# A change to a kernel

A Trainium2 kernel in raw Bass. Each change is traced through the code before it is run; then its result is given, and at the end why.

## The inputs

From the reference program:

~~~python
kernel_name = 'mk_audio_tower_d1_tok_audfeat768_r4_c40f69'
~~~

The reference program's inputs, by name, type and shape:

~~~text
x: float32 [64, 256, 192]
L0_tok_Wq: float32 [8, 16]
L0_tok_bq: float32 [8]
L0_tok_Wkv: float32 [16, 16]
L0_tok_bkv: float32 [8]
L0_attn_Wq: float32 [192, 768]
L0_attn_Wk: float32 [192, 192]
L0_attn_Wv: float32 [192, 192]
L0_attn_Wo: float32 [768, 192]
L0_ffn_in_weight: float32 [768, 192]
L0_ffn_in_bias: float32 [768]
L0_ffn_out_weight: float32 [768, 192]
~~~

## The kernel

This version passes the check below. Parts that the changes do not touch are left out, as marked.

~~~python
from contextlib import ExitStack
import numpy as np
import concourse.bass as bass
from concourse import mybir
ALU = mybir.AluOpType
ACT = mybir.ActivationFunctionType
F32 = mybir.dt.float32
F32R = mybir.dt.float32r
BF16 = mybir.dt.bfloat16
AX_X = mybir.AxisListType.X
P = 128
D = 192
D2 = D - P
DP = 2 * P
T = 16
T2 = T // 2
NH, NKV, HD = 12, 3, 64
REP = NH // NKV
DQ, DKV = NH * HD, NKV * HD
BANKW = 384
HALF = HD // 2
HID = 768
NM = HID // P
# ... lines 24 to 29 stand in the diff
    fr = np.outer(np.arange(P, dtype=np.float32), inv).astype(np.float32)
    cos, sin = np.cos(fr).astype(np.float32), np.sin(fr).astype(np.float32)
    row = np.arange(P)
    token = (row + P // 2) % P
    blk = (token[:, None] // T2 == row[None, :] // T2)
    return {
# ... lines 36 to 47 stand in the diff
        def sb(name, shape, dt=F32):
            return ctx.enter_context(nc.sbuf_tensor(name, shape, dt))
        def sem(name):
            return ctx.enter_context(nc.semaphore(name))
        RING = [ctx.enter_context(nc.psum_tensor(f"ring{a}", [P, 1536], F32)) for a in range(2)]
# ... lines 53 to 61 stand in the diff
        bias_sc = sb("bias_sc", [P, 1])
        w_raw1, w_raw2 = sb("w_raw1", [P, 1152]), sb("w_raw2", [P, 1152])
        WH1, WL1, W2S = (sb(n, [P, 1152], F32R) for n in ("WH1", "WL1", "W2S"))
        wo_sb = sb("wo_sb", [P, NM, D])
        win_raw = sb("win_raw", [P, 2 * HID])
        FH1, FL1, F2S = (sb(n, [P, HID], F32R) for n in ("FH1", "FL1", "F2S"))
        b_hid, wout_sb = sb("b_hid", [P, NM]), sb("wout_sb", [P, NM, D])
        x_sb = sb("x_sb", [P, 2, 2, D])
        x2_sb = sb("x2_sb", [P, 2, 2 * D2])
# ... lines 71 to 103 stand in the diff
            sem(n) for n in ("ln1_st", "ln1_mv", "ln1_ve", "ln1_rs", "xn_out"))
        h_kept = sem("h_kept")
# ... lines 106 to 117 stand in the diff
        hT_mm, HH_out, HL_out = sem("hT_mm"), sem("HH_out"), sem("HL_out")
        hid_mm = sem("hid_mm")
        gelu_out = sem("gelu_out")
        ffn_mm, res_out, stored = sem("ffn_mm"), sem("res_out"), sem("stored")
        x_dram = x.rearrange("s (i r) d -> s r i d", i=2)
        block = ctx.enter_context(nc.Block())
        def need(eng, s, value):
            if not isinstance(value, int) or value > 0:
                eng.wait_ge(s, value)
        def wait_apart(eng, passed, *waits):
            for s, v in waits:
                need(eng, s, v)
            eng.sem_inc(passed, 1)
# ... lines 131 to 139 left out
        def _(sp):
            for dst, src in ((wrep[:].rearrange("p j s -> p (j s)"), w_tok), (blk[:], c_blk), (bias_rows[:], b_tok),
                             (bqk_row[:, 0:P], bq_row)):
                sp.dma_start(dst, src).then_inc(s_w1, 16)
            def step(p, att, tok, ffn):
                if tok:
                    n = p + 1
                    need(sp, h_mm, n)
                    for a in range(2):
                        rows = x_dram[bass.ds(2 * n + a, 1)].rearrange("o r i d -> (o r) i d")
                        sp.dma_start(x_sb[:, :, a, :], rows).then_inc(x_loaded, 16)
                        sp.dma_start(x2_sb[:, :, a * D2:(a + 1) * D2], rows[:, :, P:D]).then_inc(x_loaded, 16)
                if ffn:
                    n = p - 1
                    sp.wait_ge(res_out, n + 1)
                    for k in range(2):
# ... lines 156 to 162 stand in the diff
            with sp.Fori(2, NP - 1) as p:
                step(p, True, True, True)
            step(NP - 1, True, False, True)
# ... lines 166 to 168 left out
        def _(act):
            act.wait_ge(x_loaded, 64)
            for dst, src in ((w_raw1, w_att1), (w_raw2, w_att2)):
                act.dma_start(dst[:], src).then_inc(s_w2, 16)
            for dst, src in ((win_raw[:, 0:HID], w_in1), (win_raw[:, HID:2 * HID], w_in2), (b_hid[:], b_in),
                             (wo_sb[:], wo.rearrange("(m r) d -> r m d", r=P)),
                             (wout_sb[:], w_out.rearrange("(m r) d -> r m d", r=P))):
                act.dma_start(dst, src).then_inc(s_w3, 16)
            act.wait_ge(s_w2, 16 * 2)
            nc.scalar.copy(WH1[:], w_raw1[:]).then_inc(s_hi, 1)
            nc.scalar.copy(W2S[:], w_raw2[:]).then_inc(s_hi, 1)
            def step(p, att, tok, ffn):
                n = p + 1
# ... lines 182 to 233 stand in the diff
                    if isinstance(p, int) and p == -1:
                        act.wait_ge(s_scaled, 4)
                    for i, bank in enumerate((B6, B7)):
                        act.wait_ge(s_masked, 2 * n + i + 1)
                        for k, (dst, bias) in enumerate(((t_v, bias_rows[:, 1:2]), (t_q, bias_sc[:]))):
                            r0 = (i ^ k) * (P // 2)
                            rows = slice(r0, r0 + P // 2)
# ... lines 241 to 258 stand in the diff
                    if isinstance(p, int) and p == -1:
                        act.wait_ge(s_w3, 16 * 5)
                        nc.scalar.copy(FH1[:], win_raw[:, 0:HID]).then_inc(s_hi, 1)
                        nc.scalar.copy(F2S[:], win_raw[:, HID:2 * HID]).then_inc(s_hi, 1)
            run(act, step)
        @block.gpsimd
# ... lines 265 to 275 stand in the diff
                    wait_apart(pool, pool_passed, (ln2_mv, done))
                    nc.gpsimd.tensor_scalar(ve2[:, a:a + 1], mv2[:, a, 1:2], EPS, None, ALU.add).then_inc(ln2_ve, 1)
                    pool.wait_ge(ln2_ve, done)
                    nc.gpsimd.tensor_tensor(rs2[:, a:a + 1], ve2[:, a:a + 1], half_neg[:, 0:1],
                                            ALU.pow).then_inc(ln2_rs, 1)
                if ffn:
# ... lines 282 to 288 stand in the diff
                                c = slice(b * BANKW, (b + 1) * BANKW)
# ... lines 290 to 304 stand in the diff
                    nc.gpsimd.tensor_tensor(rs1[:], ve1[:], half_neg[:], ALU.pow).then_inc(ln1_rs, 1)
                if att:
                    rstd2(2 * p + 1, 0)
            run(pool, step)
        @block.vector
        def _(dve):
            dve.wait_ge(s_w1, 16 * 4)
            nc.vector.tensor_scalar(wrep[:, 0, :], wrep[:, 0, :], TOK_SCALE, None, ALU.mult).then_inc(s_scaled, 1)
            nc.vector.tensor_scalar(bias_sc[:], bias_rows[:, 0:1], TOK_SCALE, None, ALU.mult).then_inc(s_scaled, 1)
            nc.vector.tensor_scalar(bqk_row[:, 0:P], bqk_row[:, 0:P], TOK_SCALE, None, ALU.mult).then_inc(s_scaled, 1)
            nc.vector.memset(bqk_row[:, P:DP], 0.0).then_inc(s_scaled, 1)
            dve.wait_ge(s_scaled, 4)
            blk_v = blk[:].rearrange("p (b s) -> p b s", s=T2)
            for j, dst in ((0, bd_qk[:, 0:P // 2]), (1, bd_qk[:, P // 2:P]),
                           (2, bd_vqv[:, 0]), (0, bd_vqv[:, 1]), (2, bd_vqv[:, 2])):
                nc.vector.tensor_tensor(dst.rearrange("p (b s) -> p b s", s=T2), blk_v,
                                        wrep[:, j:j + 1, :].broadcast_to([P, 8, T2]), ALU.mult).then_inc(s_bd, 1)
            def attention_lo():
                dve.wait_ge(s_hi, 2)
                nc.vector.tensor_tensor(WL1[:], w_raw1[:], WH1[:].bitcast(F32), ALU.subtract).then_inc(s_lo, 1)
                nc.vector.tensor_tensor(W2S[D2:P, :], w_raw2[D2:P, :], W2S[D2:P, :].bitcast(F32),
                                        ALU.subtract).then_inc(s_lo, 1)
            def ffn_lo():
                dve.wait_ge(s_hi, 4)
# ... lines 329 to 337 stand in the diff
                nc.vector.bn_aggr(mv[:, a, :], st[:, a, :]).then_inc(s_mv, 1)
            def normalise(src, mean_var, rs, dst, a):
                nc.vector.tensor_scalar(dst[:, a, 0:D], src[:, a, :], mean_var[:, a, 0:1], rs[:, a:a + 1],
                                        ALU.subtract, ALU.mult)
                return nc.vector.tensor_scalar(dst[:, a, D:DP], src[:, a, P:D], mean_var[:, a, 0:1], rs[:, a:a + 1],
                                               ALU.subtract, ALU.mult)
            def step(p, att, tok, ffn):
# ... lines 345 to 358 stand in the diff
                                                src.rearrange("p (h t d) -> p h t d", t=2, d=HALF)[:, :, ::-1, :],
# ... lines 360 to 401 stand in the diff
                if att:
                    rotate(0, (0, 1))
                if ffn:
# ... lines 405 to 410 left out
                if ffn:
                    dve.wait_ge(HH_out, p)
                    nc.vector.tensor_tensor(HL[:].rearrange("p c a t -> p (c a t)"), B6[:],
                                            HH[:].rearrange("p c a t -> p (c a t)").bitcast(F32),
                                            ALU.subtract).then_inc(HL_out, 1)
# ... lines 416 to 451 stand in the diff
                    dve.wait_ge(t_exp, 2 * n + 2)
                    nc.vector.reciprocal(t_rs[:], t_sum[:]).then_inc(t_rcp, 1)
                    dve.wait_ge(t_rcp, n + 1)
                    for a in range(2):
                        nc.vector.tensor_scalar(t_a[:, a, :], t_e[:, a, :], t_rs[:, a:a + 1], None,
# ... lines 457 to 465 stand in the diff
                    nc.vector.tensor_tensor(h_next[:], B6[:, 0:2 * D].rearrange("p (a d) -> p a d", a=2), t_q[:],
                                            ALU.add).then_inc(h_out, 1)
# ... lines 468 to 476 stand in the diff
                    dve.wait_ge(ln1_rs, n + 1)
# ... lines 478 to 485 stand in the diff
                                            ALU.add).then_inc(h2_out, 1)
                if att:
                    dve.wait_ge(h_kept, p + 1)
# ... lines 489 to 491 left out
                if tok:
                    dve.wait_ge(XH_out, n + 1)
                    nc.vector.tensor_tensor(XL[:].rearrange("p a c -> p (a c)"), B7[:],
                                            XH[:].rearrange("p a c -> p (a c)").bitcast(F32),
                                            ALU.subtract).then_inc(XL_out, 1)
# ... lines 497 to 503 left out
        def _(pe):
            def group(out_ap, terms):
                for i, (lhsT, rhs) in enumerate(terms):
                    last = nc.tensor.matmul(out_ap, lhsT, rhs, start=(i == 0), stop=(i == len(terms) - 1))
                return last
            def step(p, att, tok, ffn):
                n = p + 1
                first = {-1: "tok", 0: "att", 1: "ffn"}.get(p) if isinstance(p, int) else None
                toks_done = NP if isinstance(p, int) and p == NP else p + 1
                def qkv(a, banks=range(3)):
                    need(pe, h2_out, 2 * (p - 1) + a + 1)
                    x1h, x2h, x1l, x2l = XH[:, a, 0:P], XH[:, a, P:DP], XL[:, a, 0:P], XL[:, a, P:DP]
                    for b in banks:
                        c = slice(b * BANKW, (b + 1) * BANKW)
                        group(RING[a][:, 512 * b:512 * b + BANKW],
# ... lines 519 to 533 stand in the diff
                            pe.wait_ge(gelu_out, 6 * (p - 1) + (4 if m == 0 else 6))
# ... lines 535 to 588 stand in the diff
                        if j == 0:
                            pe.wait_ge(XL_out, toks_done)
                        if j == 2:
                            pe.wait_ge(gelu_out, 6 * (p - 1) + 2)
                        for m in (2 * j, 2 * j + 1):
                            c = slice(m * P, (m + 1) * P)
                            h1h, h2h = (HH[:, k].rearrange("p a t -> p (a t)") for k in range(2))
                            h1l, h2l = (HL[:, k].rearrange("p a t -> p (a t)") for k in range(2))
                            for i, (w, h) in enumerate(((FH1, h1h), (FL1, h1h), (F2S, h2h), (FH1, h1l), (F2S, h2l))):
                                if m == 0 and i == 3:
                                    pe.wait_ge(HL_out, p)
                                last = nc.tensor.matmul(bank[:, (m % 2) * DP:(m % 2 + 1) * DP], w[:, c], h,
                                                        start=(i == 0), stop=(i == 4))
                        last.then_inc(hid_mm, 1)
                qk_columns = (slice(1, 3), slice(0, 4, 3))
                def tok_qk_rest():
# ... lines 605 to 607 left out
                    for i in range(2):
                        dst = B7[:, 0:DP].rearrange("p (b c) -> p b c", b=4)[:, qk_columns[i]]
                        nc.tensor.matmul(dst, x2_sb[:, i], bd_qk[:], start=True, stop=True)
                def tok_qk():
                    need(pe, res_out, n - 1)
                    for i in range(2):
                        for a in range(2):
                            dst = B6[:, a * DP:(a + 1) * DP].rearrange("p (b c) -> p b c", b=4)[:, qk_columns[i]]
# ... lines 616 to 622 stand in the diff
                    for a, bank in enumerate((B6, B7)):
                        own = slice(a * D2, (a + 1) * D2)
                        last = group(bank[:, 2 * D:2 * D + P], (
                            (qkT1[:, a, 0:P], qkT1[:, a, P:DP]), (qkT2[own, 0:P], qkT2[own, P:DP])))
                    last.then_inc(s_mm, 1)
# ... lines 628 to 634 stand in the diff
                    last.then_inc(aT_mm, 1)
                def tok_h():
                    pe.wait_ge(aT_out, n + 1)
                    for a in range(2):
                        last = nc.tensor.matmul(B6[:, a * D:(a + 1) * D], t_aT[:, a, :], t_v[:, a, :],
                                                start=True, stop=True)
                    last.then_inc(h_mm, 1)
                def x_turned():
                    for a in range(2):
                        pe.wait_ge(xn_out, 2 * n + a + 1)
                        nc.tensor.transpose(B7[:, a * DP:a * DP + P], xn[:, a, 0:P], ident[:])
                        last = nc.tensor.transpose(B7[:, a * DP + P:(a + 1) * DP], xn[:, a, P:DP], ident[:])
                    last.then_inc(xT_mm, 1)
                def hn_turned():
                    pe.wait_ge(hn_out, 2 * p)
                    pe.wait_ge(h_out, toks_done)
                    for c in range(2):
                        for a in range(2):
                            last = nc.tensor.transpose(B6[:, (2 * c + a) * P:(2 * c + a + 1) * P],
                                                       hn[:, a, c * P:(c + 1) * P], ident[:])
                    last.then_inc(hT_mm, 1)
                def output(a):
                    if first == "att":
                        pe.wait_ge(s_w3, 16 * 5)
                    for t in range(6):
                        if t % 4 == 0:
                            pe.wait_ge(OT_out, 4 * p + 2 * a + t // 4 + 1)
                        last = nc.tensor.matmul(RING[a][:, 1024:1024 + D], OT[:, a, t * P:(t + 1) * P], wo_sb[:, t, :],
                                                start=(t == 0), stop=(t == 5))
                    last.then_inc(y_mm, 1)
                if first == "tok":
                    pe.wait_ge(s_bd, 5)
                if first == "att":
                    pe.wait_ge(s_lo, 2)
                if first == "ffn":
                    pe.wait_ge(s_lo, 4)
# ... lines 671 to 675 left out
                if ffn:
# ... lines 677 to 679 left out
                if att:
                    qk_turned(0)
                if ffn:
# ... lines 683 to 728 stand in the diff
        "w_tok": np.tile(np.concatenate([tok_Wq.T, tok_Wkv.T], axis=1), (P // T, 1)),
# ... lines 730 to 736 stand in the diff
    }
_INS = ["x", "L0_tok_Wq", "L0_tok_bq", "L0_tok_Wkv", "L0_tok_bkv", "L0_attn_Wq", "L0_attn_Wk", "L0_attn_Wv",
        "L0_attn_Wo", "L0_ffn_in_weight", "L0_ffn_in_bias", "L0_ffn_out_weight"]
# ... lines 740 to 755 left out
~~~

## The check

Each version is built for the chip and then run in the instruction-level simulator with its race detector on. The run must end, and the outputs must be finite and agree with the reference within bounds. A version can fail by a data race, a semaphore race, a deadlock, NaN or inf, wrong values, a read of memory that it has not written, or a refusal by the build. The simulator fills memory that was never written with NaN and refuses most reads of bytes that still belong to an earlier tile.

## Change 1, to the kernel above

~~~diff
--- before.py
+++ after.py
@@ -24,6 +24,10 @@
 SCALE = float(np.float32((HD * 4 / 12) ** -0.5))
 TOK_SCALE = float(np.float32(1.0) / np.sqrt(np.float32(D)))
 EPS = 1e-5
+HEADS = (0, 4, 1, 5, 2, 6, 3, 7, 8, 10, 9, 11)
+SLOT = {h: h if h < 8 else (8, 9, 10, 11)[h - 8] for h in range(NH)}
+SCORE_ORDER = (0, 4, 1, 5, 8, 6, 9, 7, 2, 10, 3, 11)
+BANK_ENDS = (7, 3, 11)
 NEG = -1e30
 def const_tables():
     inv = (1.0 / np.power(np.float32(10000.0), np.arange(0, HD, 2, dtype=np.float32) / np.float32(HD))).astype(np.float32)
@@ -36,12 +40,13 @@
         "ident": np.eye(P, dtype=np.float32),
         "rope_c": np.concatenate([cos, cos], 1)[token],
         "rope_s": np.concatenate([sin, -sin], 1)[token],
+        "rope_qc": (np.concatenate([cos, cos], 1)[token] * np.float32(SCALE)).astype(np.float32),
+        "rope_qs": (np.concatenate([sin, -sin], 1)[token] * np.float32(SCALE)).astype(np.float32),
         "score_mask": np.where(blk, 0.0, NEG).astype(np.float32),
         "block_ones": (row[:, None] // T == np.arange(P // 2)[None, :] // T2).astype(np.float32),
-        "head_sel": np.repeat(np.eye(NH, dtype=np.float32), P, axis=1),
     }
 def program(nc, x, w_tok, b_tok, bq_row, w_att1, w_att2, wo, w_in1, w_in2, b_in, w_out,
-            c_ident, c_rope_c, c_rope_s, c_mask, c_blk, c_sel, out):
+            c_ident, c_rope_c, c_rope_s, c_rope_qc, c_rope_qs, c_mask, c_blk, out):
     NSEQ = x.shape[0]
     NP = NSEQ // 2
     with ExitStack() as ctx:
@@ -53,9 +58,9 @@
         B6 = ctx.enter_context(nc.psum_tensor("bank6", [P, 512], F32))
         B7 = ctx.enter_context(nc.psum_tensor("bank7", [P, 512], F32))
         ident, rope_c, rope_s = sb("ident", [P, P]), sb("rope_c", [P, HD]), sb("rope_s", [P, HD])
+        rope_qc, rope_qs = sb("rope_qc", [P, HD]), sb("rope_qs", [P, HD])
         smask, blk = sb("smask", [P, P]), sb("blk", [P, P // 2])
-        sel_f, sel = sb("sel_f", [NH, NH * P]), sb("sel", [P, NH * P], BF16)
-        half_neg, warm = sb("half_neg", [P, 2]), sb("warm", [P, 1])
+        half_neg, neg_one, warm = sb("half_neg", [P, 2]), sb("neg_one", [P, REP]), sb("warm", [P, 1])
         wrep = sb("wrep", [P, 3, T2])
         bd_qk, bd_vqv = sb("bd_qk", [P, P]), sb("bd_vqv", [P, 3, P // 2])
         bqk_row, bias_rows = sb("bqk_row", [P, DP]), sb("bias_rows", [P, 2])
@@ -71,33 +76,29 @@
         qkT1, qkT2 = sb("qkT1", [P, 2, DP]), sb("qkT2", [P, DP])
         t_q = sb("t_q", [P, 2, D])
         t_s, t_e, t_a, t_aT = (sb(n, [P, 2, P]) for n in ("t_s", "t_e", "t_a", "t_aT"))
-        t_max, t_neg, t_sum, t_rs = (sb(n, [P, 2]) for n in ("t_max", "t_neg", "t_sum", "t_rs"))
+        t_neg, t_sum, t_rs = (sb(n, [P, 2]) for n in ("t_neg", "t_sum", "t_rs"))
         t_v, h_next, h_cur = (sb(n, [P, 2, D]) for n in ("t_v", "h_next", "h_cur"))
         st1, mv1, ve1, rs1 = sb("st1", [P, 2, 6]), sb("mv1", [P, 2, 2]), sb("ve1", [P, 2]), sb("rs1", [P, 2])
         xn = sb("xn", [P, 2, DP])
         XH, XL = sb("XH", [P, 2, DP], F32R), sb("XL", [P, 2, DP], F32R)
         rot_c, rot_s = sb("rot_c", [P, 2, DQ + DKV]), sb("rot_s", [P, 2, DQ + DKV])
-        q_tok, k_tok = sb("q_tok", [P, 2, DQ]), sb("k_tok", [P, 2, NKV, 2, HD])
-        QH = sb("QH", [P, 2, DQ], F32R)
-        QX = sb("QX", [P, 2, 2, DQ], F32R)
-        KD = sb("KD", [P, 2, NKV, P], F32R)
-        KH, KL = sb("KH", [P, 2, NKV, 2 * P], F32R), sb("KL", [P, 2, NKV, 2 * P], F32R)
-        m_q, negmT = sb("m_q", [P, 2, NH]), sb("negmT", [P, 2, P], BF16)
-        E = sb("E", [P, 2, NKV, 512])
-        v1 = sb("v1", [P, 2, NKV, HD + 1])
-        rden, O_sb, OT = sb("rden", [P, 2, 2, 6]), sb("O_sb", [P, 2, DQ]), sb("OT", [P, 2, DQ])
+        q_tok, k_tok = sb("q_tok", [P, 2, DQ]), sb("k_tok", [P, 2, DP])
+        qkT = sb("qkT", [P, 2, DQ + DP])
+        m_neg, e_sum, e_rcp = (sb(n, [P, 2, NH]) for n in ("m_neg", "e_sum", "e_rcp"))
+        E, ET = sb("E", [P, 2, NH * P]), sb("ET", [P, 2, NH * P])
+        v_tok, OT = sb("v_tok", [P, 2, DKV]), sb("OT", [P, 2, DQ])
         h2 = sb("h2", [P, 2, D])
         st2, mv2, ve2, rs2 = sb("st2", [P, 2, 6]), sb("mv2", [P, 2, 2]), sb("ve2", [P, 2]), sb("rs2", [P, 2])
         hn = sb("hn", [P, 2, DP])
         HH, HL = sb("HH", [P, 2, 2, P], F32R), sb("HL", [P, 2, 2, P], F32R)
         G, out_sb = sb("G", [P, NM, 2 * P]), sb("out_sb", [P, 2, D])
         s_const, s_w1, s_w2, s_w3 = sem("s_const"), sem("s_w1"), sem("s_w2"), sem("s_w3")
-        s_scaled, s_bd, s_hi, s_lo, s_zero, s_sel, s_warm = (
-            sem(n) for n in ("s_scaled", "s_bd", "s_hi", "s_lo", "s_zero", "s_sel", "s_warm"))
+        s_scaled, s_bd, s_hi, s_lo, s_zero, s_warm = (
+            sem(n) for n in ("s_scaled", "s_bd", "s_hi", "s_lo", "s_zero", "s_warm"))
         pool_passed, dve_passed = sem("pool_passed"), sem("dve_passed")
         x_loaded = sem("x_loaded")
         qkT_mm, s_mm, aT_mm, h_mm = (sem(n) for n in ("qkT_mm", "s_mm", "aT_mm", "h_mm"))
-        qkT_out, s_masked, s_max, s_neg = (sem(n) for n in ("qkT_out", "s_masked", "s_max", "s_neg"))
+        tqk_out, s_masked, s_max = (sem(n) for n in ("tqk_out", "s_masked", "s_max"))
         t_exp, t_rcp, t_norm = sem("t_exp"), sem("t_rcp"), sem("t_norm")
         aT_out, vq_out, h_out = sem("aT_out"), sem("vq_out"), sem("h_out")
         ln1_st, ln1_mv, ln1_ve, ln1_rs, xn_out = (
@@ -106,12 +107,12 @@
         xT_mm, XH_out, XL_out = sem("xT_mm"), sem("XH_out"), sem("XL_out")
         qkv_mm = sem("qkv_mm")
         rot_out = sem("rot_out")
-        v1_out, q_out = sem("v1_out"), sem("q_out")
-        qT_mm, QH_out, KH_out, QL_out, QX_out = (
-            sem(n) for n in ("qT_mm", "QH_out", "KH_out", "QL_out", "QX_out"))
-        mx_mm, m_out, mT_mm, negm_out = (sem(n) for n in ("mx_mm", "m_out", "mT_mm", "negm_out"))
-        st_mm, exp_out = sem("st_mm"), sem("exp_out")
-        pv_mm, rden_out, O_out, oT_mm, OT_out = (sem(n) for n in ("pv_mm", "rden_out", "O_out", "oT_mm", "OT_out"))
+        v_out, q_out = sem("v_out"), sem("q_out")
+        qT_mm, qT_out = sem("qT_mm"), sem("qT_out")
+        sc_mm, max_out, exp_out = sem("sc_mm"), sem("max_out"), sem("exp_out")
+        rcp_out, prob_out = sem("rcp_out"), sem("prob_out")
+        ET_mm, ET_out = sem("ET_mm"), sem("ET_out")
+        pv_mm, OT_out = sem("pv_mm"), sem("OT_out")
         y_mm, h2_out = sem("y_mm"), sem("h2_out")
         ln2_st, ln2_mv, ln2_ve, ln2_rs, hn_out = (
             sem(n) for n in ("ln2_st", "ln2_mv", "ln2_ve", "ln2_rs", "hn_out"))
@@ -156,7 +157,8 @@
                         sp.dma_start(out[bass.ds(2 * n, 2), k * D2:(k + 1) * D2].rearrange("a r d -> r a d"),
                                      out_sb[(1 - k) * D2:(2 - k) * D2]).then_inc(stored, 16)
             step(-1, False, True, False)
-            for dst, src in ((smask, c_mask), (ident, c_ident), (rope_c, c_rope_c), (rope_s, c_rope_s), (sel_f, c_sel)):
+            for dst, src in ((smask, c_mask), (ident, c_ident), (rope_c, c_rope_c), (rope_s, c_rope_s),
+                             (rope_qc, c_rope_qc), (rope_qs, c_rope_qs)):
                 sp.dma_start(dst[:], src).then_inc(s_const, 16)
             step(0, True, True, False)
             step(1, True, True, True)
@@ -182,52 +184,37 @@
                 if ffn:
                     act.wait_ge(hT_mm, p)
                     nc.scalar.copy(HH[:].rearrange("p c a t -> p (c a t)"), B6[:]).then_inc(HH_out, 1)
-                def q_hi(a):
-                    act.wait_ge(qT_mm, 2 * p + a + 1)
-                    nc.scalar.copy(QH[:, a, :], RING[a][:, 0:DQ]).then_inc(QH_out, 1)
-                def k_hi(a):
-                    if isinstance(p, int) and p == 0 and a == 0:
-                        act.wait_ge(s_zero, 6)
-                    for k in range(2):
-                        rows = slice(k * HD, (k + 1) * HD)
-                        nc.scalar.copy(KH[rows, a, :, k * P:(k + 1) * P], RING[a][rows, 1024:1024 + 2 * DKV].rearrange(
-                            "p (g t) -> p g t", g=NKV)).then_inc(KH_out, 1)
+                def qk_turned(a):
+                    for b in range(2):
+                        c = slice(512 * b, 512 * (b + 1))
+                        act.wait_ge(qT_mm, 4 * p + 2 * a + b + 1)
+                        nc.scalar.copy(qkT[:, a, c], RING[a][:, c]).then_inc(qT_out, 1)
                 if ffn:
                     act.wait_ge(s_warm, p)
                     nc.scalar.activation(warm[:], warm[:], ACT.Gelu).then_inc(s_warm, 1)
                 if att:
-                    q_hi(0)
-                if att and not ffn:
-                    k_hi(0)
+                    qk_turned(0)
                 if ffn:
                     for m in range(NM):
-                        if att and m == 2:
-                            k_hi(0)
                         act.wait_ge(hid_mm, 3 * (p - 1) + m // 2 + 1)
                         bank = (B7, B6, B7)[m // 2]
                         nc.scalar.activation(G[:, m, :], bank[:, (m % 2) * DP:(m % 2 + 1) * DP], ACT.Gelu,
                                              bias=b_hid[:, m:m + 1]).then_inc(gelu_out, 1)
                 if att:
-                    q_hi(1)
-                    k_hi(1)
-                    for a in range(2):
-                        act.wait_ge(KH_out, 4 * p + 2 * a + 2)
-                        act.wait_ge(QH_out, 2 * p + a + 1)
-                        for k in range(2):
-                            own = slice(k * HD, (k + 1) * HD)
-                            nc.scalar.copy(QX[own, a, k, :], QH[own, a, :].bitcast(F32)).then_inc(QX_out, 1)
-                            nc.scalar.copy(KD[own, a], KH[own, a, :, k * P:(k + 1) * P].bitcast(F32)).then_inc(QX_out, 1)
+                    qk_turned(1)
                 def score_exp(a, g):
-                    act.wait_ge(st_mm, 6 * p + 3 * a + g + 1)
-                    nc.scalar.activation(E[:, a, g, :], RING[a][:, 512 * g:512 * (g + 1)], ACT.Exp,
-                                         scale=SCALE).then_inc(exp_out, 1)
+                    act.wait_ge(max_out, 6 * p + 3 * a + g + 1)
+                    for s in range(REP * g, REP * (g + 1)):
+                        last = nc.scalar.activation(E[:, a, s * P:(s + 1) * P], RING[a][:, s * P:(s + 1) * P], ACT.Exp,
+                                                    bias=m_neg[:, a, s:s + 1], accum_out=e_sum[:, a, s:s + 1])
+                    last.then_inc(exp_out, 1)
                 if att:
                     for g in range(NKV):
                         score_exp(0, g)
-                if att:
                     score_exp(1, 0)
-                if tok:
-                    act.wait_ge(s_neg, n + 1)
+                    score_exp(1, 1)
+                if tok:
+                    act.wait_ge(s_max, n + 1)
                     for a in range(2):
                         nc.scalar.activation(t_e[:, a, :], t_s[:, a, :], ACT.Exp, bias=t_neg[:, a:a + 1],
                                              accum_out=t_sum[:, a:a + 1]).then_inc(t_exp, 1)
@@ -241,18 +228,21 @@
                             nc.scalar.activation(dst[rows], bank[rows, 0:2 * D].rearrange("p (a d) -> p a d", a=2),
                                                  ACT.Identity, bias=bias[rows]).then_inc(vq_out, 1)
                 if att:
-                    for g in range(1, NKV):
-                        score_exp(1, g)
+                    score_exp(1, 2)
                 if tok:
                     act.wait_ge(aT_mm, n + 1)
                     nc.scalar.copy(t_aT[:].rearrange("p a c -> p (a c)"), B7[:, 0:DP]).then_inc(aT_out, 1)
-                def o_turned(a):
+                def heads_out(a):
                     for b, c in enumerate((slice(0, 512), slice(512, DQ))):
-                        act.wait_ge(oT_mm, 4 * p + 2 * a + b + 1)
+                        act.wait_ge(pv_mm, 4 * p + 2 * a + b + 1)
                         nc.scalar.copy(OT[:, a, c], RING[a][:, c]).then_inc(OT_out, 1)
                 if att:
-                    o_turned(0)
-                    o_turned(1)
+                    for g in range(NKV):
+                        act.wait_ge(ET_mm, 6 * p + 3 + g + 1)
+                        nc.scalar.copy(ET[:, 1, 512 * g:512 * (g + 1)],
+                                       RING[1][:, 512 * g:512 * (g + 1)]).then_inc(ET_out, 1)
+                    heads_out(0)
+                    heads_out(1)
                 if tok:
                     act.wait_ge(xT_mm, n + 1)
                     nc.scalar.copy(XH[:].rearrange("p a c -> p (a c)"), B7[:]).then_inc(XH_out, 1)
@@ -265,11 +255,7 @@
         def _(pool):
             nc.gpsimd.memset(half_neg[:], -0.5).then_inc(s_zero, 1)
             nc.gpsimd.memset(warm[:], 0.0).then_inc(s_warm, 1)
-            nc.gpsimd.memset(v1[:, :, :, HD:HD + 1], 1.0).then_inc(s_zero, 1)
-            for zeroed in (KH[:], KL[:]):
-                nc.gpsimd.memset(zeroed.bitcast(F32), 0.0).then_inc(s_zero, 1)
-            for zeroed in (negmT[:], sel[:]):
-                nc.gpsimd.memset(zeroed, 0.0).then_inc(s_zero, 1)
+            nc.gpsimd.memset(neg_one[:], -1.0).then_inc(s_zero, 1)
             def step(p, att, tok, ffn):
                 n = p + 1
                 def rstd2(done, a):
@@ -282,7 +268,7 @@
                     rstd2(2 * p, 1)
                 if att:
                     for a in range(2):
-                        need(pool, qT_mm, 2 * (p - 1) + a + 1)
+                        need(pool, qT_mm, 4 * (p - 1) + 2 * a + 2)
                         for b in range(3):
                             pool.wait_ge(rot_out, 6 * p + 3 * a + b + 1)
                             if b < 2:
@@ -290,15 +276,28 @@
                                 nc.gpsimd.tensor_tensor(q_tok[:, a, c], rot_c[:, a, c], rot_s[:, a, c],
                                                         ALU.add).then_inc(q_out, 1)
                             else:
-                                c = slice(DQ, DQ + DKV)
-                                kc, ks = (r[:, a, c].rearrange("p (g o d) -> p g o d", g=NKV, o=1)
-                                          .broadcast_to([P, NKV, 2, HD]) for r in (rot_c, rot_s))
-                                nc.gpsimd.tensor_tensor(k_tok[:, a], kc, ks, ALU.add).then_inc(q_out, 1)
+                                c = slice(DQ, DQ + 2 * HD)
+                                nc.gpsimd.tensor_tensor(k_tok[:, a, 0:2 * HD], rot_c[:, a, c], rot_s[:, a, c],
+                                                        ALU.add).then_inc(q_out, 1)
+                                c = slice(DQ + 2 * HD, DQ + DKV)
+                                kc, ks = (r[:, a, c].rearrange("p (o d) -> p o d", o=1).broadcast_to([P, 2, HD])
+                                          for r in (rot_c, rot_s))
+                                nc.gpsimd.tensor_tensor(k_tok[:, a, 2 * HD:].rearrange("p (o d) -> p o d", o=2),
+                                                        kc, ks, ALU.add).then_inc(q_out, 1)
                     wait_apart(pool, pool_passed, (h2_out, 2 * p))
                     nc.gpsimd.tensor_copy(h_cur[:], h_next[:]).then_inc(h_kept, 1)
-                if tok:
-                    wait_apart(pool, pool_passed, (s_max, n + 1))
-                    nc.gpsimd.tensor_scalar(t_neg[:], t_max[:], -1.0, None, ALU.mult).then_inc(s_neg, 1)
+                    for a in range(2):
+                        for g in range(NKV):
+                            done, own = 6 * p + 3 * a + g + 1, slice(REP * g, REP * (g + 1))
+                            pool.wait_ge(exp_out, done)
+                            nc.gpsimd.tensor_tensor(e_rcp[:, a, own], e_sum[:, a, own], neg_one[:],
+                                                    ALU.pow).then_inc(rcp_out, 1)
+                            pool.wait_ge(rcp_out, done)
+                            probs = E[:, a, 512 * g:512 * (g + 1)].rearrange("p (h k) -> p h k", h=REP)
+                            nc.gpsimd.tensor_tensor(
+                                probs, probs, e_rcp[:, a, own].rearrange("p (h o) -> p h o", o=1)
+                                .broadcast_to([P, REP, P]), ALU.mult).then_inc(prob_out, 1)
+                if tok:
                     wait_apart(pool, pool_passed, (ln1_mv, 2 * n + 2))
                     nc.gpsimd.tensor_scalar(ve1[:], mv1[:, :, 1], EPS, None, ALU.add).then_inc(ln1_ve, 1)
                     pool.wait_ge(ln1_ve, n + 1)
@@ -329,9 +328,6 @@
                 nc.vector.tensor_tensor(FL1[:], win_raw[:, 0:HID], FH1[:].bitcast(F32), ALU.subtract).then_inc(s_lo, 1)
                 nc.vector.tensor_tensor(F2S[D2:P, :], win_raw[D2:P, HID:2 * HID], F2S[D2:P, :].bitcast(F32),
                                         ALU.subtract).then_inc(s_lo, 1)
-            def selectors():
-                dve.wait_ge(s_zero, 6)
-                nc.vector.tensor_copy(sel[0:NH], sel_f[:]).then_inc(s_sel, 1)
             def stats(src, st, mv, a, s_st, s_mv, done):
                 nc.vector.bn_stats(st[:, a, :], src[:, a, :]).then_inc(s_st, 1)
                 wait_apart(dve, dve_passed, (s_st, done))
@@ -345,14 +341,15 @@
                 n = p + 1
                 def rotate(a, banks):
                     if banks[0] == 0:
-                        need(dve, q_out, 6 * (p - 1) + 3 * a + 3)
+                        need(dve, q_out, 8 * (p - 1) + 4 * a + 4)
                     for b in banks:
                         heads = 6 if b < 2 else NKV
                         src = RING[a][:, 512 * b:512 * b + heads * HD]
                         c = slice(b * BANKW, b * BANKW + heads * HD)
                         dve.wait_ge(qkv_mm, 6 * p + 3 * a + b + 1)
-                        cos = rope_c[:].rearrange("p (o d) -> p o d", o=1).broadcast_to([P, heads, HD])
-                        sin = rope_s[:].rearrange("p (o t d) -> p o t d", o=1, t=2).broadcast_to([P, heads, 2, HALF])
+                        cos_t, sin_t = (rope_qc, rope_qs) if b < 2 else (rope_c, rope_s)
+                        cos = cos_t[:].rearrange("p (o d) -> p o d", o=1).broadcast_to([P, heads, HD])
+                        sin = sin_t[:].rearrange("p (o t d) -> p o t d", o=1, t=2).broadcast_to([P, heads, 2, HALF])
                         nc.vector.tensor_tensor(rot_c[:, a, c].rearrange("p (h d) -> p h d", d=HD),
                                                 src.rearrange("p (h d) -> p h d", d=HD), cos, ALU.mult)
                         nc.vector.tensor_tensor(rot_s[:, a, c].rearrange("p (h t d) -> p h t d", t=2, d=HALF),
@@ -360,42 +357,18 @@
                                                 sin, ALU.mult).then_inc(rot_out, 1)
                 def v_out_of_psum(a):
                     need(dve, pv_mm, 4 * (p - 1) + 2 * a + 2)
-                    if isinstance(p, int) and p == 0 and a == 0:
-                        dve.wait_ge(s_zero, 6)
-                    nc.vector.tensor_copy(v1[:, a, :, 0:HD], RING[a][:, 1024 + DKV:1024 + 2 * DKV].rearrange(
-                        "p (g d) -> p g d", g=NKV)).then_inc(v1_out, 1)
-                def qk_lo(a):
-                    dve.wait_ge(QH_out, 2 * p + a + 1)
-                    for k in range(2):
-                        own, other = slice(k * HD, (k + 1) * HD), slice((1 - k) * HD, (2 - k) * HD)
-                        nc.vector.tensor_tensor(QX[other, a, k, :], RING[a][own, 0:DQ], QH[own, a, :].bitcast(F32),
-                                                ALU.subtract)
-                    dve.wait_ge(KH_out, 4 * p + 2 * a + 2)
-                    for k in range(2):
-                        rows = slice(k * HD, (k + 1) * HD)
-                        last = nc.vector.tensor_tensor(
-                            KL[rows, a, :, k * P:(k + 1) * P],
-                            RING[a][rows, 1024:1024 + 2 * DKV].rearrange("p (g t) -> p g t", g=NKV),
-                            KH[rows, a, :, k * P:(k + 1) * P].bitcast(F32), ALU.subtract)
-                    last.then_inc(QL_out, 1)
+                    nc.vector.tensor_copy(v_tok[:, a], RING[a][:, 1024 + DKV:1024 + 2 * DKV]).then_inc(v_out, 1)
                 def key_max(a):
-                    dve.wait_ge(mx_mm, 2 * p + a + 1)
-                    nc.vector.reduce_max(m_q[:, a, :], RING[a][:].rearrange("p (h k) -> p h k", k=P),
-                                         AX_X).then_inc(m_out, 1)
-                def minus_max(a):
-                    dve.wait_ge(mT_mm, 2 * p + a + 1)
-                    nc.vector.tensor_scalar(negmT[0:NH, a, :], RING[a][0:NH, 1024:1024 + P], -1.0, None,
-                                            ALU.mult).then_inc(negm_out, 1)
-                def o_normalised(a, b):
-                    done = 4 * p + 2 * a + b + 1
-                    o_ps = RING[a][:, 512 * b:512 * b + 6 * (HD + 1)].rearrange("p (h e) -> p h e", e=HD + 1)
-                    dve.wait_ge(pv_mm, done)
-                    nc.vector.reciprocal(rden[:, a, b], o_ps[:, :, HD]).then_inc(rden_out, 1)
-                    dve.wait_ge(rden_out, done)
-                    nc.vector.tensor_tensor(
-                        O_sb[:, a, b * BANKW:(b + 1) * BANKW].rearrange("p (h d) -> p h d", h=6), o_ps[:, :, 0:HD],
-                        rden[:, a, b].rearrange("p (h o) -> p h o", o=1).broadcast_to([P, 6, HD]),
-                        ALU.mult).then_inc(O_out, 1)
+                    for g in range(NKV):
+                        dve.wait_ge(sc_mm, 6 * p + 3 * a + (2, 1, 3)[g])
+                        nc.vector.tensor_reduce(
+                            m_neg[:, a, REP * g:REP * (g + 1)],
+                            RING[a][:, 512 * g:512 * (g + 1)].rearrange("p (h k) -> p h k", k=P),
+                            AX_X, ALU.max, negate=True).then_inc(max_out, 1)
+                def probs_turned(g):
+                    dve.wait_ge(ET_mm, 6 * p + g + 1)
+                    nc.vector.tensor_copy(ET[:, 0, 512 * g:512 * (g + 1)],
+                                          RING[0][:, 512 * g:512 * (g + 1)]).then_inc(ET_out, 1)
                 if ffn:
                     dve.wait_ge(h2_out, 2 * p)
                     stats(h2, st2, mv2, 1, ln2_st, ln2_mv, 2 * p)
@@ -416,36 +389,34 @@
                 if att:
                     rotate(1, (1, 2))
                     v_out_of_psum(1)
-                    qk_lo(0)
-                    qk_lo(1)
                     key_max(0)
                 if ffn:
                     dve.wait_ge(ffn_mm, 2 * p)
                     need(dve, stored, 32 * (p - 1))
                     nc.vector.tensor_tensor(out_sb[:], B6[:, 0:2 * D].rearrange("p (a d) -> p a d", a=2), h2[:],
                                             ALU.add).then_inc(res_out, 1)
-                if att:
-                    minus_max(0)
-                if att:
-                    key_max(1)
                 if tok:
                     dve.wait_ge(qkT_mm, n + 1)
                     if isinstance(p, int) and p == -1:
                         dve.wait_ge(s_bd, 5)
                     nc.vector.tensor_tensor(qkT1[:], B6[:].rearrange("p (a c) -> p a c", a=2),
                                             bqk_row[:].rearrange("p (o c) -> p o c", o=1).broadcast_to([P, 2, DP]), ALU.add)
-                    nc.vector.tensor_tensor(qkT2[:], B7[:, 0:DP], bqk_row[:], ALU.add).then_inc(qkT_out, 1)
-                if att:
-                    minus_max(1)
+                    nc.vector.tensor_tensor(qkT2[:], B7[:, 0:DP], bqk_row[:], ALU.add).then_inc(tqk_out, 1)
+                if att:
+                    key_max(1)
+                    probs_turned(0)
+                    probs_turned(1)
                 if tok:
                     if isinstance(p, int) and p == -1:
-                        dve.wait_ge(s_const, 16 * 5)
+                        dve.wait_ge(s_const, 16 * 6)
                     dve.wait_ge(s_mm, n + 1)
                     for a, bank in enumerate((B6, B7)):
                         nc.vector.tensor_tensor(t_s[:, a, :], bank[:, 2 * D:2 * D + P], smask[:],
                                                 ALU.add).then_inc(s_masked, 1)
                     dve.wait_ge(s_masked, 2 * n + 2)
-                    nc.vector.reduce_max(t_max[:], t_s[:], AX_X).then_inc(s_max, 1)
+                    nc.vector.tensor_reduce(t_neg[:], t_s[:], AX_X, ALU.max, negate=True).then_inc(s_max, 1)
+                if att:
+                    probs_turned(2)
                 if tok:
                     if isinstance(p, int) and p == -1:
                         attention_lo()
@@ -457,9 +428,6 @@
                                                 ALU.mult).then_inc(t_norm, 1)
                 if isinstance(p, int) and p == 0:
                     ffn_lo()
-                if att:
-                    for a, b in ((0, 0), (0, 1), (1, 0)):
-                        o_normalised(a, b)
                 if tok:
                     dve.wait_ge(h_mm, n + 1)
                     need(dve, h_kept, n)
@@ -468,9 +436,6 @@
                     dve.wait_ge(h_out, n + 1)
                     for a in range(2):
                         nc.vector.bn_stats(st1[:, a, :], h_next[:, a, :]).then_inc(ln1_st, 1)
-                if att:
-                    o_normalised(1, 1)
-                if tok:
                     wait_apart(dve, dve_passed, (ln1_st, 2 * n + 2))
                     for a in range(2):
                         nc.vector.bn_aggr(mv1[:, a, :], st1[:, a, :]).then_inc(ln1_mv, 1)
@@ -478,8 +443,6 @@
                     need(dve, xT_mm, n)
                     for a in range(2):
                         normalise(h_next, mv1, rs1, xn, a).then_inc(xn_out, 1)
-                    if isinstance(p, int) and p == -1:
-                        selectors()
                 def residual(a):
                     dve.wait_ge(y_mm, 2 * p + a + 1)
                     nc.vector.tensor_tensor(h2[:, a, :], RING[a][:, 1024:1024 + D], h_cur[:, a, :],
@@ -519,15 +482,13 @@
                               ((x1h, WH1[:, c]), (x1h, WL1[:, c]), (x1l, WH1[:, c]),
                                (x2h, W2S[:, c]), (x2l, W2S[:, c]))).then_inc(qkv_mm, 1)
                 def qk_turned(a):
-                    pe.wait_ge(q_out, 6 * p + 3 * a + 2)
-                    for t in range(6):
-                        nc.tensor.transpose(RING[a][:, t * P:(t + 1) * P], q_tok[:, a, t * P:(t + 1) * P], ident[:])
-                    pe.wait_ge(q_out, 6 * p + 3 * a + 3)
-                    pe.wait_ge(v1_out, 2 * p + a + 1)
-                    for g in range(NKV):
-                        last = nc.tensor.transpose(RING[a][:, 1024 + g * P:1024 + (g + 1) * P],
-                                                   k_tok[:, a, g].rearrange("p o d -> p (o d)"), ident[:])
-                    last.then_inc(qT_mm, 1)
+                    for t in range(8):
+                        if t in (0, 3, 6):
+                            pe.wait_ge(q_out, 8 * p + 4 * a + (1, 2, 4)[t // 3])
+                        src = q_tok[:, a, t * P:(t + 1) * P] if t < 6 else k_tok[:, a, (t - 6) * P:(t - 5) * P]
+                        last = nc.tensor.transpose(RING[a][:, t * P:(t + 1) * P], src, ident[:])
+                        if t % 4 == 3:
+                            last.then_inc(qT_mm, 1)
                 def ffn_second(a):
                     for m in range(NM):
                         if m in (0, 4):
@@ -535,54 +496,30 @@
                         last = nc.tensor.matmul(B6[:, a * D:(a + 1) * D], G[:, m, a * P:(a + 1) * P], wout_sb[:, m, :],
                                                 start=(m == 0), stop=(m == NM - 1))
                     last.then_inc(ffn_mm, 1)
-                def scores_for_max(a):
-                    pe.wait_ge(QL_out, 2 * p + a + 1)
-                    for t in range(6):
-                        last = nc.tensor.matmul(RING[a][:, t * DP:(t + 1) * DP], QH[:, a, t * P:(t + 1) * P],
-                                                KH[:, a, t // 2, :], start=True, stop=True)
-                    last.then_inc(mx_mm, 1)
-                def max_turned(a):
-                    pe.wait_ge(m_out, 2 * p + a + 1)
-                    nc.tensor.transpose(RING[a][0:NH, 1024:1024 + P], m_q[:, a, :], ident[:]).then_inc(mT_mm, 1)
                 def scores(a):
-                    pe.wait_ge(QX_out, 8 * p + 4 * a + 4)
-                    for g in range(NKV):
-                        for odd in range(2):
-                            base = 512 * g + odd * DP
-                            own = slice(g * DP, (g + 1) * DP)
-                            nc.tensor.matmul(RING[a][:, base:base + DP], KD[:, a, g], QX[:, a, odd, own],
-                                             start=(odd == 0), stop=False, skip_group_check=True)
-                            nc.tensor.matmul(RING[a][:, base:base + DP], KL[:, a, g, odd * P:(odd + 1) * P], QH[:, a, own],
-                                             start=False, stop=False, skip_group_check=True)
-                        if g == 0:
-                            pe.wait_ge(negm_out, 2 * p + a + 1)
-                            if first == "att":
-                                pe.wait_ge(s_sel, 1)
-                        for odd in range(2):
-                            base = 512 * g + odd * DP
-                            for t in range(2):
-                                h = REP * g + 2 * t + odd
-                                last = nc.tensor.matmul(RING[a][:, base + t * P:base + (t + 1) * P],
-                                                        sel[:, h * P:(h + 1) * P], negmT[:, a, :],
-                                                        start=False, stop=True, skip_group_check=True)
-                        last.then_inc(st_mm, 1)
-                def probs_v(a, heads=range(NH)):
-                    for h in heads:
-                        g, pos = h // REP, (h % 2) * 2 + (h % REP) // 2
-                        if h % REP == 0:
-                            pe.wait_ge(exp_out, 6 * p + 3 * a + g + 1)
-                        col = 512 * (h // 6) + (h % 6) * (HD + 1)
-                        last = nc.tensor.matmul(RING[a][:, col:col + HD + 1], E[:, a, g, pos * P:(pos + 1) * P],
-                                                v1[:, a, g, :], start=True, stop=True)
-                        if h % 6 == 5:
-                            last.then_inc(pv_mm, 1)
-                def o_turned(a):
-                    for t in range(6):
-                        if t % 3 == 0:
-                            pe.wait_ge(O_out, 4 * p + 2 * a + t // 3 + 1)
-                        last = nc.tensor.transpose(RING[a][:, t * P:(t + 1) * P], O_sb[:, a, t * P:(t + 1) * P], ident[:])
-                        if t in (3, 5):
-                            last.then_inc(oT_mm, 1)
+                    pe.wait_ge(qT_out, 4 * p + 2 * a + 2)
+                    pe.wait_ge(v_out, 2 * p + a + 1)
+                    for h in SCORE_ORDER:
+                        t, half = divmod(HEADS.index(h), 2)
+                        rows, s, k0 = slice(half * HD, (half + 1) * HD), SLOT[h], DQ + (P if h >= 8 else 0)
+                        last = nc.tensor.matmul(RING[a][:, s * P:(s + 1) * P], qkT[rows, a, t * P:(t + 1) * P],
+                                                qkT[rows, a, k0:k0 + P], start=True, stop=True)
+                        if h in BANK_ENDS:
+                            last.then_inc(sc_mm, 1)
+                def probs_turned(a, g):
+                    pe.wait_ge(prob_out, 6 * p + 3 * a + g + 1)
+                    for s in range(REP * g, REP * (g + 1)):
+                        last = nc.tensor.transpose(RING[a][:, s * P:(s + 1) * P], E[:, a, s * P:(s + 1) * P], ident[:])
+                    last.then_inc(ET_mm, 1)
+                def probs_v(a):
+                    for b, (cols, pair) in enumerate((((0, 512), (0, 1)), ((1024, 1280), (2, 2)))):
+                        pe.wait_ge(ET_out, 6 * p + 3 * a + 2 + b)
+                        n_cols = cols[1] - cols[0]
+                        for k, g in enumerate(pair):
+                            src = ET[:, a, cols[0] + k * n_cols:cols[1] + k * n_cols]
+                            last = nc.tensor.matmul(RING[a][k * HD:(k + 1) * HD, 512 * b:512 * b + n_cols],
+                                                    v_tok[:, a, g * HD:(g + 1) * HD], src, start=True, stop=True)
+                        last.then_inc(pv_mm, 1)
                 def ffn_first():
                     pe.wait_ge(HH_out, p)
                     for j, bank in enumerate((B7, B6, B7)):
@@ -616,7 +553,7 @@
                             last = nc.tensor.matmul(dst, x_sb[:, i, a, 0:P], bd_qk[:], start=True, stop=True)
                     last.then_inc(qkT_mm, 1)
                 def tok_v_scores():
-                    pe.wait_ge(qkT_out, n + 1)
+                    pe.wait_ge(tqk_out, n + 1)
                     for i, bank in enumerate((B6, B7)):
                         nc.tensor.matmul(bank[:, 0:2 * D], bd_vqv[:, i:i + 2].rearrange("p b c -> p (b c)"),
                                          x_sb[:, i].rearrange("p a d -> p (a d)"), start=True, stop=True)
@@ -628,7 +565,7 @@
                 def tok_probs_turned():
                     pe.wait_ge(vq_out, 4 * n + 4)
                     if first == "tok":
-                        pe.wait_ge(s_const, 16 * 5)
+                        pe.wait_ge(s_const, 16 * 6)
                     for a in range(2):
                         pe.wait_ge(t_norm, 2 * n + a + 1)
                         last = nc.tensor.transpose(B7[:, a * P:(a + 1) * P], t_a[:, a, :], ident[:])
@@ -683,46 +620,41 @@
                     ffn_first()
                 if att:
                     qk_turned(1)
+                    scores(0)
                 if ffn:
                     ffn_second(0)
-                if att:
-                    scores_for_max(0)
-                if ffn:
                     ffn_second(1)
-                if att:
-                    scores_for_max(1)
                 if tok:
                     tok_qk_rest()
-                if att:
-                    max_turned(0)
-                if tok:
                     tok_qk()
                 if att:
-                    scores(0)
-                    max_turned(1)
+                    scores(1)
+                    probs_turned(0, 0)
+                    probs_turned(0, 1)
                 if tok:
                     tok_v_scores()
                 if att:
-                    scores(1)
+                    probs_turned(0, 2)
                     probs_v(0)
                 if tok:
                     tok_probs_turned()
                 if att:
-                    probs_v(1, range(0, 6))
+                    probs_turned(1, 0)
+                    probs_turned(1, 1)
                 if tok:
                     tok_h()
                 if att:
-                    probs_v(1, range(6, NH))
-                    o_turned(0)
-                    o_turned(1)
+                    probs_turned(1, 2)
                     output(0)
+                    probs_v(1)
                 if tok:
                     x_turned()
                 if att:
                     output(1)
             run(pe, step)
 def laid_out(x, tok_Wq, tok_bq, tok_Wkv, tok_bkv, Wq, Wk, Wv, Wo, in_weight, in_bias, out_weight):
-    w_att = np.concatenate([Wq, Wk, Wv], axis=1)
+    order = [h * HD + d for h in HEADS for d in range(HD)]
+    w_att = np.concatenate([Wq[:, order], Wk, Wv], axis=1)
     w_in = in_weight.T
     return {
         "x": x,
@@ -730,7 +662,7 @@
         "b_tok": np.tile(np.stack([tok_bq, tok_bkv], axis=1), (P // T2, 1)),
         "bq_row": np.tile(tok_bq[None, :], (P, P // T2)),
         "w_att1": w_att[0:P], "w_att2": np.concatenate([w_att[P:D], w_att[P:D]], axis=0),
-        "wo": Wo,
+        "wo": Wo[order],
         "w_in1": w_in[0:P], "w_in2": np.concatenate([w_in[P:D], w_in[P:D]], axis=0),
         "b_in": in_bias.reshape(NM, P).T,
         "w_out": out_weight,
~~~

### Trace

1. Hunks in order.
- Constants `HEADS`, `SLOT` (identity), `SCORE_ORDER`, `BANK_ENDS`.
- Tables `rope_qc`, `rope_qs` added, `head_sel` dropped; `s_const` now reaches 16 * 6.
- SBUF: `neg_one`, `qkT`, `m_neg`, `e_sum`, `e_rcp`, `ET`, `v_tok` added; `k_tok` becomes [P, 2, 256]. The hi/lo buffers of q and k go.
- Semaphores renamed; `sc_mm`, `max_out`, `rcp_out`, `prob_out`, `ET_mm`, `ET_out` are new.
- ACT: `qk_turned` copies RING banks 0 and 1; `score_exp` runs per head; ET copies for a=1; `heads_out`.
- Pool: memsets cut to two `s_zero` increments; `q_out` counts 4 per a; normalisation of `E`.
- DVE: `key_max` per bank, `probs_turned` for a=0, negated `t_neg`.
- PE: new `qk_turned`, `scores`, `probs_turned`, `probs_v`; new order.
- Host: `Wq[:, order]`, `Wo[order]`.

2. `q_out` and `qT_mm`. Pool increments `q_out` 1 + 1 + 2 = 4 per a. PE waits for 8p+4a+1 at t=0, +2 at t=3 and +4 at t=6. Tiles 0 to 2 are columns 0:384, tiles 3 to 5 are 384:768, and tiles 6 and 7 are `k_tok`, so each wait covers its source. `qT_mm` rises at t=3 and t=7, 4 per p, matching ACT's `4 * p + 2 * a + b + 1` and Pool's `4 * (p - 1) + 2 * a + 2`. ACT reads bank 0 after t=3 while PE writes bank 1, a different bank. The dropped `v1_out` wait guarded bank 2, which `qk_turned` no longer writes; `scores` carries `pe.wait_ge(v_out, 2 * p + a + 1)` before writing it.

3. Head layout. `HEADS.index(h)` puts heads 0 to 3 in half 0 and heads 4 to 7 in half 1; k tile 6 holds group 0 in rows 0:64 and group 1 in rows 64:128. Heads 8, 9 are half 0 and 10, 11 half 1, against tile 7, which holds group 2 twice. `probs_v` b=0 puts head t in rows 0:64 and head 4+t in rows 64:128 at column block t. For b=1, `n_cols` = 256: k=0 reads 1024:1280 (heads 8, 9), k=1 reads 1280:1536 (10, 11), giving blocks (8, 10) and (9, 11). That is `HEADS`, so `Wo[order]` agrees.

4. Row tiles in `scores`. `rows` starts at partition 0 or 64, so the matmuls run in two row tiles. Bank is s // 4. The sequence as head (tile, bank): 0 (lo, 0), 4 (hi, 1), 1 (lo, 0), 5 (hi, 1), 8 (lo, 2), 6 (hi, 1), 9 (lo, 2), 7 (hi, 1), 2 (lo, 0), 10 (hi, 2), 3 (lo, 0), 11 (hi, 2). Bank 0 is only lo and bank 1 only hi. Does bank 2 take both tiles? Heads 8 and 9 write RING[a][:, 1024:1280] from rows 0:64, and heads 10 and 11 write RING[a][:, 1280:1536] from rows 64:128, all on 128 partitions, so on every quadrant.

5. What orders head 9 against head 10? The only waits in `scores` are `qT_out` and `v_out`, before the loop. Increments sit on heads 7, 3 and 11; PE waits on none of them. Between heads 9 and 10 stand only the matmuls of 7 and 2. The Trainium skill, "PSUM — Partial Sum Buffer", states that different row tiles cannot access one bank at the same time, that software must synchronise them, and that such writes were measured to raise the collision error. The Trainium skill, "TensorE: Matmul & The Clock Gate", states that matmuls start and end in program order, but that those in different row groups run concurrently, starting about 4 ns apart. Ordered starts and ends do not put the end of 9 before the start of 10. Head 2 shares 9's row tile, which may space them in time, yet no semaphore states it. Bank 2 thus has writes from two row tiles with no synchronisation, first at p=0, a=0.

6. `key_max`. `sc_mm` rises in the order bank 1 (head 7), bank 0 (head 3), bank 2 (head 11). The waits (2, 1, 3)[g] match. At g=0 DVE reads bank 0 while PE may write head 11 into bank 2: separate banks. ACT's `max_out` wait 6p+3a+g+1 follows DVE's read of bank g, and PE's overwrite of it waits `prob_out`, which follows `exp_out` through Pool.

7. `score_exp` increments only on the fourth activation; ScalarE's queue is strict FIFO, and the four write disjoint columns. `e_sum` is first written there through `accum_out`. Pool waits `exp_out`, then `rcp_out` for its own write. `neg_one` is written on Pool at the start, with the same partitions per core; the p=-1 step follows with waits on Pool's own later increments such as `ln1_ve`. No wait on `s_zero` remains.

8. `ET_out` has two incrementers: DVE for a=0, ACT for a=1. Can a PE wait be met by the wrong one? At p=0, `probs_v(0)` waits 2 and 3. ACT's increments need `ET_mm` ≥ 4, issued by PE after those waits, so only DVE supplies them. `probs_v(1)` waits 5 and 6; DVE's three were already observed, and its next needs `ET_mm` ≥ 7, later in PE's stream. At the last p the counts shift by 6p alike. For b=0 PE writes bank 0 once groups 0 and 1 are copied; bank 2 may still be read, with no overlap. k=0 and k=1 are column tiles on disjoint quadrants, which is allowed.

9. Deadlock. PE order: `tok_qk`, `scores(1)`, `probs_turned(0, 0)`, `(0, 1)`, `tok_v_scores`. DVE: `tqk_out`, `key_max(1)`, two copies, then `s_mm`. Each need precedes. ACT: `score_exp(1, 1)`, `s_max`, `score_exp(1, 2)`, `aT_mm`, ET copies, `heads_out(0)`. PE's `probs_turned(1, 2)` needs `score_exp(1, 2)`, already passed; `output(0)` needs `heads_out(0)`, which needs `ET_mm` 6p+6, issued just before. `probs_v(1)` then finds `ET_out` at 6p+6. Pool's `ln1_mv` wait follows `tok_h`, which needs `prob_out` only up to (1, 1), earlier in Pool's stream. No cycle appears.

10. Reuse across trips. `output(0)` writes bank 2 of RING[0] after `ET_out` 6p+3 was seen. `qkT` is rewritten after `qT_mm` of the next trip, which completes after `scores`. `E` is rewritten after `max_out`, behind the next `sc_mm`, behind the transposes. `m_neg` is rewritten after `sc_mm`, which follows PE's `prob_out` waits. `e_rcp` follows the same chain. The rope tables sit under `s_const` 96, which DVE waits at p=-1. Values: `SCALE` is folded into q, the max is negated, and plain fp32 operands replace the split, so the softmax is exact in form.

11. Counts, layout and ordering between engines close. The one open fault is steps 4 and 5: bank 2 written from two row tiles within one unsynchronised run, present in every call of `scores`. The spacing by heads 7 and 2 leaves some room for the detector to accept it. The forecast is a PSUM bank conflict at the first `scores(0)`.

Verdict before the run: it fails with a data race (chance of passing: 38 in 100).

### Result

The version failed with a data race.

~~~text
PsumBankConflict: PSUM bank conflict (core 0): PE WRITE(ring0) and the earlier PE WRITE(ring0) both use PSUM bank 2, partitions 0-31, and nothing orders them: the earlier instruction is PE instruction #73 and engine PE is only synchronized with PE instructions through #58. PSUM collision: two Tensor Engine matmuls from different row tiles (stationary operands at SBUF partitions 0 and 64, tiling mode 64x128) write the same PSUM bank quadrant (partitions 0-127 and 0-127) without ordering. The PE array runs different row tiles of one tiling mode concurrently; on trn2 this is NRT error 1004 (PSUM_COLLISION) at 4 or more fp32 columns per matmul and silently wrong sums at 1-2 columns.
Prior Instruction I-1361 :  PE Matmult out=[dt.float32@ring0_set+1152:[[1536, 128], [1, 128]]] in=[dt.float32@qkT_set+896:[[2048, 64], [1, 128]], dt.float32@qkT_set+640:[[2048, 64], [1, 128]]] start_tensor_calc=True stop_tensor_calc=True tile_size=(64, 128) tile_position=(0, 0) 
Current Instruction I-1364 :  PE Matmult out=[dt.float32@ring0_set+1280:[[1536, 128], [1, 128]]] in=[dt.float32@qkT_set+131968:[[2048, 64], [1, 128]], dt.float32@qkT_set+131584:[[2048, 64], [1, 128]]] start_tensor_calc=True stop_tensor_calc=True tile_size=(64, 128) tile_position=(64, 0) 
~~~

## Trying a fix

Steps 4 and 5 found this fault. The message's I-1361 at `ring0_set+1152` is head 9 (#73, row tile 0); I-1364 at +1280 is head 10 (row tile 64). PE is synchronised only through #58. A wait before head 10 on head 7's `sc_mm` increment must cover heads 8 and 9.

~~~diff
--- before.py
+++ after.py
@@ -501,4 +501,6 @@
                     pe.wait_ge(v_out, 2 * p + a + 1)
                     for h in SCORE_ORDER:
+                        if h == 10:
+                            pe.wait_ge(sc_mm, 6 * p + 3 * a + 1)
                         t, half = divmod(HEADS.index(h), 2)
                         rows, s, k0 = slice(half * HD, (half + 1) * HD), SLOT[h], DQ + (P if h >= 8 else 0)
~~~

Head 7 follows heads 8 and 9, and matmuls complete in order, so its increment covers both before heads 10 and 11 write bank 2. The wait serves both values of `a`, needs only an increment already issued by PE, and changes no count. The risks are a detector that does not let head 7's completion cover another row tile, and a later race or value fault that the first stop hid. Chance of passing: 82 in 100.

The patched version passed the check.

The run confirms that ordering heads 8 and 9 before head 10 ends the conflict, in the simulator and not on a chip. The patch cures the fault and keeps the change. Its wait counts head 7's increment, so heads 10 and 11, and head 3 between them, also wait for head 7, a bank 1 write that bank 2 does not need, and that overlap is given up. "must cover heads 8 and 9" holds because matmuls complete in program order.

## Why change 1 failed

The Trainium skill, "PSUM — Partial Sum Buffer", has the rule: different row tiles must not access one bank at once, and software has to synchronise them. The earlier score matmuls used operands on all 128 partitions, so they had one row tile. A chip is exposed too: at 128 columns the skill gives error 1004 when the writes overlap; whether heads 7 and 2 space them apart is not run.

The trace in hindsight. The forecast was right. Steps 4 and 5 decided it: they found both row tiles in bank 2 and asked what orders head 9 against head 10. The doubt of steps 5 and 11, that heads 7 and 2 might space the writes enough, is settled for the detector, which refuses them. Step 7's ordering of `neg_one` rested on `run`, which is not printed. Step 10 called the softmax exact in form and did not estimate the rounding; the patched version keeps those lines and met the bounds in the simulator. The trace named no second fault, and the patched version showed none in the check.

To carry over. When a change slices matmul operands to start at different partitions, such as 0 and 64, list row tile and PSUM bank for every matmul in issue order. Where one bank quadrant is written from both tiles in one tiling mode, look for a PE wait or an explicit PE drain before the first matmul of the other tile, the wait on an increment carried by the last matmul of the first tile that wrote that bank quadrant, by a later matmul that completes after it, or by work of another engine that waited for it; matmuls placed in between are no substitute.
